# A change to a kernel

A Trainium2 kernel in raw Bass. Each change is traced through the code before it is run; then its result is given, and at the end why.

## The inputs

From the reference program:

~~~python
kernel_name = 'mk_conv_seq_d1_conv_nhwc512_ba675f'
_drawn_inputs = setup_inputs
def setup_inputs(seed: int = 0):
    np.random.seed(seed)
    _w = jnp.asarray
    def _rec_inputs():
        import jax
        import jax.numpy as jnp
        _gk = jax.random.key(seed)
        x = 7.22e-05 + 1 * jax.random.normal(jax.random.fold_in(_gk, 1), (16, 32, 32, 512), jnp.float32)
        return x
    x = _rec_inputs()
    def _L0_conv_setup():
        import jax, jax.numpy as jnp
        import numpy as np
        GROUPS = 32
        EPS = 1e-05
        HEAD_DIM = 64
        def group_norm(x, gamma, beta):
            B, L, C = x.shape
            g = x.reshape(B, L, GROUPS, C // GROUPS)
            mean = g.mean(axis=(1, 3), keepdims=True)
            var = g.var(axis=(1, 3), keepdims=True)
            g = (g - mean) * jax.lax.rsqrt(var + EPS)
            return g.reshape(B, L, C) * gamma + beta
        key = jax.random.key(seed)
        ks = jax.random.split(key, 4)
        B, H, W, C = (16, 32, 32, 512)
        x = jax.random.normal(ks[0], (B, H, W, C), dtype=jnp.float32)
        timesteps = jax.random.randint(ks[1], (B,), 0, 1000)
        gamma = jnp.ones((C,), jnp.float32)
        beta = jnp.zeros((C,), jnp.float32)
        w_qkv = jax.random.normal(ks[2], (C, 3 * C), dtype=jnp.float32) * (1.0 / np.sqrt(C))
        b_qkv = jnp.zeros((3 * C,), jnp.float32)
        w_out = jax.random.normal(ks[3], (C, C), dtype=jnp.float32) * (1.0 / np.sqrt(C))
        b_out = jnp.zeros((C,), jnp.float32)
        return {'x': x, 'timesteps': timesteps, 'gamma': gamma, 'beta': beta, 'w_qkv': w_qkv, 'b_qkv': b_qkv, 'w_out': w_out, 'b_out': b_out}
    _L0_conv_all = _L0_conv_setup()
    _L0_conv_in = {k: v for k, v in _L0_conv_all.items() if k in ('timesteps', 'gamma', 'beta', 'w_qkv', 'b_qkv', 'w_out', 'b_out', )}
    del _L0_conv_all
    return {
        "x": x,
        "L0_conv_timesteps": _L0_conv_in["timesteps"],
        "L0_conv_gamma": _L0_conv_in["gamma"],
        "L0_conv_beta": _L0_conv_in["beta"],
        "L0_conv_w_qkv": _L0_conv_in["w_qkv"],
        "L0_conv_b_qkv": _L0_conv_in["b_qkv"],
        "L0_conv_w_out": _L0_conv_in["w_out"],
        "L0_conv_b_out": _L0_conv_in["b_out"],
    }
def setup_inputs(seed=0):
    import zlib
    import numpy as np
    out = dict(_drawn_inputs(seed))
    spreads = {'L0_conv_gamma': (1.0, 0.2),
     'L0_conv_beta': (0.0, 0.1),
     'L0_conv_b_qkv': (0.0, 0.1),
     'L0_conv_b_out': (0.0, 0.1)}
    factors = {}
    for name, (base, spread) in spreads.items():
        noise = np.random.default_rng([zlib.crc32(name.encode()), seed]).standard_normal(out[name].shape)
        drawn = base * np.exp(spread * noise) if base else spread * noise
        out[name] = jnp.asarray(drawn.astype(out[name].dtype))
    for name, factor in factors.items():
        out[name] = (out[name] * factor).astype(out[name].dtype)
    return out
~~~

## The kernel

This version passes the check below. Parts that the changes do not touch are left out, as marked.

~~~python
from contextlib import ExitStack
import concourse.bass as bass
from concourse import mybir
F32 = mybir.dt.float32
F32R = mybir.dt.float32r
ALU = mybir.AluOpType
ACT = mybir.ActivationFunctionType
AX_X = mybir.AxisListType.X
P = 128
BATCH, HH, WW, C = 16, 32, 32, 512
L = HH * WW
D = 64
NH = C // D
NPAIR = NH // 2
CT = C // P
TT = L // P
HALF = 512
NHALF = L // HALF
GROUPS = 32
GC = C // GROUPS
EPS = 1e-5
SCALE = 1.0 / 8.0
STEPS = NH * TT
LAG = 2
NSLOT = 4
NRES = 4
QK_ORDER = [(1, 0), (1, 1), (0, 0), (0, 1)]
QK_ITEMS = len(QK_ORDER)
PV_COST, PART_COST = 0.9, 0.86
COST = {"x": 0.5, "group_mean": 0.1, "group_var": 0.1, "qk": 0.86, "v": 3.5, "max": 0.2, "max_row": 0.2,
        "denominator": 1.8, "reciprocal_row": 0.2, "out": 3.5}
READ = {"x": 0.8, "group_mean": 0.3, "group_var": 0.3, "qk": 3.5, "v": 1.5, "max": 0.8, "max_row": 0.4,
        "denominator": 0.4, "reciprocal_row": 0.4, "out": 0.8}
NO_BANK = ("qk_part", "statistics", "scale", "normalize")
def of_next(job):
    kind, n = job[0], job[1]
    return kind in ("qk", "qk_part") and (n == 0 or job[1:4] in EARLY) or kind in ("max", "max_row") and n < 2
EARLY = [(1, *QK_ORDER[0])]
def whole_qk(job):
    return [("qk_part", *job, ct) for ct in range(CT - 1)] + [("qk", *job)]
def schedule(prepare_next):
    ahead = [[] for _ in range(STEPS + 1)]
    behind = [[] for _ in range(STEPS + 1)]
    def project(jobs, start):
        for i, job in enumerate(jobs):
            entries = whole_qk(job)
            behind[start + 2 * i] += entries[:2]
            behind[start + 2 * i + 1] += entries[2:]
    def maxima(h, steps):
        for qt, s in enumerate(steps):
            ahead[s].append(("max", h, qt, 0))
            behind[s].insert(0, ("max", h, qt, 1))
    def qk_jobs(pair):
        return [(pair, *item) for item in QK_ORDER]
    for pair in range(1, NPAIR):
        jobs = [job for job in qk_jobs(pair) if job not in EARLY]
        project(jobs, 0 if pair == 1 else 16 * pair - 18)
    if prepare_next:
        for tt in range(TT):
            behind[38 + tt].append(("x", tt))
        for i in range(CT):
            behind[38 + TT // 2 + i].append(("statistics", i, 0))
        for i in range(CT):
            behind[38 + TT + i // 2].append(("statistics", i, 1))
        behind[48].append(("group_mean",))
        behind[49].append(("group_var",))
        behind[50].append(("scale",))
        for i in range(CT):
            behind[50 + i // 2].append(("normalize", i))
        project(qk_jobs(0), 52)
        maxima(0, range(59, 64))
    for h in range(2, NH):
        at = 8 * (h - 1) - 2
        maxima(h, range(at, at + 8))
        behind[at + 8].append(("max_row", h))
    for h in range(NH - 1):
        behind[8 * h + 9].append(("denominator", h))
        behind[8 * h + 10].append(("reciprocal_row", h))
    tail = ahead[STEPS]
    if prepare_next:
        max0 = [("max", 0, qt, i) for qt in range(5, TT) for i in range(NHALF)]
        max1 = [("max", 1, qt, i) for qt in range(TT) for i in range(NHALF)]
        tail += [("v", 0), *max0[:2], ("v", 1), ("denominator", NH - 1), *max0[2:4], ("v", 2)]
        tail += [("reciprocal_row", NH - 1), *max0[4:], *whole_qk(EARLY[0]), ("max_row", 0)]
        for tt in range(TT):
            tail += [("out", tt), *max1[2 * tt:2 * tt + 2]]
        tail += [("v", 3), ("max_row", 1)] + [("v", tt) for tt in range(4, TT)]
    else:
        tail += [("denominator", NH - 1), ("reciprocal_row", NH - 1)] + [("out", tt) for tt in range(TT)]
    return ahead, behind
def first_schedule():
    jobs = [("x", tt) for tt in range(TT)] + [("statistics", ct, i) for i in range(NHALF) for ct in range(CT)]
    jobs += [("group_mean",), ("group_var",), ("scale",)] + [("normalize", ct) for ct in range(CT)]
    for item in QK_ORDER:
        jobs += whole_qk((0, *item))
    jobs += [("max", 0, qt, half) for qt in range(TT) for half in range(NHALF)] + [("max_row", 0)]
    for job in EARLY:
        jobs += whole_qk(job)
    jobs += [("max", 1, qt, half) for qt in range(TT) for half in range(NHALF)] + [("max_row", 1)]
    return [jobs + [("v", tt) for tt in range(TT)]], [[]]
class Jobs:
    def __init__(self, schedule):
        self.ahead, self.behind = schedule
        self.bank, self.no, self.total = {}, {}, [0, 0]
        now, free, held = 0.0, [0.0, 0.0], None
        for a, b in zip(self.ahead, self.behind):
            now += PV_COST
            for n, job in enumerate(a + b):
                if n == len(a):
                    now += PV_COST
                part = job[0] == "qk_part"
                whole = ("qk", *job[1:4]) if part else job
                if job[0] in NO_BANK and not part:
                    continue
                if whole not in self.bank:
                    bank = 0 if free[0] <= free[1] else 1
                    if held is not None:
                        bank = 1 - held
                    self.bank[whole], self.no[whole] = bank, self.total[bank]
                    self.total[bank] += 1
                bank = self.bank[whole]
                now = max(now, free[bank]) + (PART_COST if part else COST[job[0]])
                if job[0] in ("qk", "qk_part"):
                    held = bank if part else None
                if not part:
                    free[bank] = now + READ[job[0]]
FIRST = Jobs(first_schedule())
LOOP = Jobs(schedule(True))
LAST = Jobs(schedule(False))
class Body:
    def __init__(self, b, prepares, jobs, loops):
        self.b = b
        self.prepares = prepares
        self.jobs, self.loops = jobs, loops
    def bank(self, job):
        return self.jobs.bank[("qk", *job[1:4]) if job[0] == "qk_part" else job]
    def before(self, bank):
        return 0 if self.loops is None else self.loops * LOOP.total[bank] + FIRST.total[bank]
    def free(self, job):
        return self.before(self.bank(job)) + self.jobs.no[job]
    def done(self, job):
        return self.before(self.bank(job)) + (self.jobs.no[job] + 1)
def build(nc, x, gamma, beta, w_qkv, b_qkv, w_out, b_out, out):
    x_flat = x.rearrange("b h w c -> (b h w c)")
    out_flat = out.rearrange("b h w c -> (b h w c)")
    with ExitStack() as ctx:
        def sb(name, shape, dt=F32):
            return ctx.enter_context(nc.sbuf_tensor(name, shape, dt))
        def ps(name, shape):
            return ctx.enter_context(nc.psum_tensor(name, shape, F32))
        def sem(name):
            return ctx.enter_context(nc.semaphore(name))
        wqkv = sb("wqkv", [P, CT, 3 * C])
        wout = sb("wout", [P, CT, C])
# ... lines 155 to 164 left out
        xn = sb("xn", [P, CT, L])
# ... lines 166 to 174 left out
        mul = sb("mul", [P, CT])
        off = sb("off", [P, CT])
# ... lines 177 to 192 left out
        o_cat = sb("o_cat", [P, NPAIR, L])
        recip_dram = nc.dram_tensor("recip_dram", [2, TT, P], F32, kind="Internal").ap()
        def res(tt):
            return prob[:, (tt % NRES) // 2, (tt % 2) * HALF:(tt % 2 + 1) * HALF]
        scores = ps("scores", [P, 2, L])
        pv = ps("pv", [P, L])
        spare = ps("spare", [P, 2, HALF])
# ... lines 200 to 202 left out
        s_x_load = [sem(f"s_x_load{i}") for i in range(2)]
        s_stat = sem("s_stat")
        s_rstd = sem("s_rstd")
        s_xn = sem("s_xn")
        s_filled = [sem(f"s_filled{i}") for i in range(2)]
        s_taken = [sem(f"s_taken{i}") for i in range(2)]
        s_qk_hi = sem("s_qk_hi")
# ... lines 210 to 225 left out
        s_o_norm = sem("s_o_norm")
# ... lines 227 to 229 left out
        NLOAD = 16 * (2 * CT + 2 + 2 * 2 + 2)
        NCONST = 4
        NSTAT = 7
        NSUM = TT - 1
        first = Body(None, 0, FIRST, None)
        last = Body(BATCH - 1, None, LAST, BATCH - 1)
        def looped(b):
            return Body(b, b + 1, LOOP, b)
        def half(i):
            return slice(i * HALF, (i + 1) * HALF)
        def tile(i):
            return slice(i * P, (i + 1) * P)
        def tokens(dram, start):
            return dram[bass.ds(start, P * C)].rearrange("(p c) -> p c", c=C)
        def image_of(body, job):
            return body.prepares if of_next(job) else body.b
        def last_of_banks(body, jobs):
            return [[job for job in jobs if body.bank(job) == i][-1] for i in range(2)
                    if any(body.bank(job) == i for job in jobs)]
        def qk_hi_value(body, job):
            _, pair, which, i = job
            return image_of(body, job) * (NPAIR * QK_ITEMS) + (QK_ITEMS * pair + QK_ORDER.index((which, i)) + 1)
        def divided_at(s):
            return s // TT - 2 if s % TT == 0 and s >= 2 * TT else None
# ... lines 254 to 256 left out
            def early(value):
                return value if isinstance(value, int) else sp.snap(value)
            def start_of(n, tt):
                return early(n * (L * C) + tt * P * C)
            def load_x(body, tt):
                n = body.prepares
                start = start_of(n, tt)
                if tt >= 2:
                    job = ("x", tt - 2)
                    sp.wait_ge(s_taken[body.bank(job)], body.done(job))
                elif body is not first:
                    sp.wait_ge(s_v_hi, n * TT)
                sp.dma_start(xt[:, tt % 2, :], tokens(x_flat, start)).then_inc(s_x_load[tt % 2], 16)
            def second_hi(body, job):
                _, pair, which, i = job
                slots = slice(2 * pair % NSLOT, 2 * pair % NSLOT + 2)
                sp.wait_ge(s_qk_hi, qk_hi_value(body, job))
                sp.dma_start((q_twin[D:P, slots, half(i)], k_aug[0:D, slots, half(i)])[which].bitcast(F32),
                             (q_twin, k_stack)[which][0:D, slots, half(i)].bitcast(F32)).then_inc(s_second_hi[(which, i) == QK_ORDER[-1]], 16)
            def shift_row(body, job):
                h = job[1]
                sp.wait_ge(s_taken[body.bank(job)], body.done(job))
                sp.dma_start(q_aug[D:D + 1, h % NSLOT, :].bitcast(F32).rearrange("a (t p) -> a t p", p=P),
                             neg_max[:, :].bitcast(F32)
                             ).then_inc(s_shift, 16)
            def recip_rows(body, job):
                h = job[1]
                rows = slice(D * (h % 2), D * (h % 2) + D)
                sp.wait_ge(s_taken[body.bank(job)], body.done(job))
                sp.dma_start(recip_dram[h % 2, :, :], recip_t[:, :]).then_inc(s_recip_row, 16)
                sp.wait_ge(s_recip_row, body.b * (16 * NH) + 16 * (h + 1))
                sp.dma_start(side[rows, :],
                             recip_dram[h % 2, :, :].rearrange("(a t) p -> a (t p)", a=1).broadcast_to([D, L])
                             ).then_inc(s_recip_all[h % 2], 16)
# ... lines 291 to 302 left out
            def store(body, job):
                tt = job[1]
                start = start_of(body.b, tt)
                sp.wait_ge(s_taken[body.bank(job)], body.done(job))
                sp.dma_start(tokens(out_flat, start), res(tt)).then_inc(s_store[tt % NRES], 16)
            def run(body):
                if body is not last:
                    load_x(body, 0)
                    load_x(body, 1)
                for s, (ahead, behind) in enumerate(zip(body.jobs.ahead, body.jobs.behind)):
                    if s == STEPS:
                        for tt in range(NRES):
                            load_res(body, tt)
                    for job in ahead + behind:
                        if job[0] == "x" and job[1] + 2 < TT:
                            load_x(body, job[1] + 2)
                        if job[0] == "qk":
                            second_hi(body, job)
                        if job[0] == "max_row":
                            shift_row(body, job)
                        if job[0] == "reciprocal_row":
                            recip_rows(body, job)
                        if job[0] == "out":
                            store(body, job)
                            if job[1] + NRES < TT:
                                load_res(body, job[1] + NRES)
# ... lines 329 to 346 left out
                sp.wait_ge(s_store[i], BATCH * 32)
        @block.tensor
        def _(pe):
            def project(job, bank, ct):
                pair, which, i = job[1:4]
                return pe.matmul(bank, wqkv[:, ct, which * C + pair * P:which * C + (pair + 1) * P],
                                 xn[:, ct, half(i)], start=(ct == 0), stop=(ct == CT - 1), skip_group_check=True)
            def do(body, job):
                kind = job[0]
                if kind in NO_BANK and kind != "qk_part":
                    return
                if kind == "qk_part":
                    whole = ("qk", *job[1:4])
                    bank = spare[:, body.bank(whole), :]
                    if job[4] == 0:
                        if not (body is first and body.jobs.no[whole] == 0):
                            pe.wait_ge(s_taken[body.bank(whole)], body.free(whole))
                        if job[1] == 0:
                            pe.wait_ge(s_xn, body.prepares * CT + CT)
                    project(whole, bank, job[4])
                    return
                if kind == "qk":
                    project(job, spare[:, body.bank(job), :], CT - 1).then_inc(s_filled[body.bank(job)], 1)
                    return
                bank = spare[:, body.bank(job), :]
                if not (body is first and body.jobs.no[job] == 0):
                    pe.wait_ge(s_taken[body.bank(job)], body.free(job))
                if kind == "x":
                    tt = job[1]
                    pe.wait_ge(s_x_load[tt % 2], body.prepares * (8 * TT) + 16 * (tt // 2 + 1))
                    for ct in range(CT):
                        mm = pe.transpose(bank[:, tile(ct)], xt[:, tt % 2, tile(ct)], ident[:, :])
                elif kind == "group_mean":
                    pe.wait_ge(s_stat, body.prepares * NSTAT + 2)
                    mm = pe.matmul(bank[:, 0:2 * CT], group[:, :], chan[:, :, :].rearrange("p t s -> p (t s)"),
                                   start=True, stop=True)
                elif kind == "group_var":
                    pe.wait_ge(s_stat, body.prepares * NSTAT + 4)
                    mm = pe.matmul(bank[:, 0:CT], group[:, :], dev2[:, :], start=True, stop=True)
                elif kind == "v":
                    for ct in range(CT):
                        mm = pe.matmul(bank, xn[:, ct, tile(job[1])], wqkv[:, ct, 2 * C:3 * C],
                                       start=(ct == 0), stop=(ct == CT - 1))
                elif kind == "max":
                    _, h, qt, i = job
                    if h % 2 == 0 and qt % (TT // 2) == 0 and i == 0:
# ... lines 393 to 396 left out
                        if other:
                            pe.wait_ge(s_taken[body.bank(other[-1])], body.done(other[-1]))
                        count = 16 if late else 16 * (QK_ITEMS - 1)
                        pe.wait_ge(s_second_hi[late], (image_of(body, job) * NPAIR + (h // 2 + 1)) * count)
# ... lines 401 to 412 left out
                elif kind == "reciprocal_row":
                    pe.wait_ge(s_o, body.b * NH + (job[1] + 1))
                    made = ("denominator", job[1])
                    if body.bank(made) != body.bank(job):
                        pe.wait_ge(s_taken[body.bank(made)], body.done(made))
                    mm = pe.transpose(bank[0:TT, 0:P], recip[:, :], ident[:, :])
                elif kind == "out":
                    if job[1] == 0:
                        pe.wait_ge(s_o_norm, body.b * NH + NH)
                    for ct in range(CT):
                        mm = pe.matmul(bank, o_cat[:, ct, tile(job[1])], wout[:, ct, :],
                                       start=(ct == 0), stop=(ct == CT - 1))
                mm.then_inc(s_filled[body.bank(job)], 1)
            def step_scores(b, s):
                h, kt = s // TT, s % TT
                slot = h % NSLOT
                if kt == 0:
                    pe.wait_ge(s_shift, b * (16 * NH) + 16 * (h + 1))
                if s >= 2:
                    pe.wait_ge(s_exp, b * STEPS + (s - 1))
                for i in range(NHALF):
                    pe.matmul(scores[:, s % 2, half(i)], k_stack[:, slot, tile(kt)], q_twin[:, slot, half(i)],
                              start=True, stop=False)
                for i in range(NHALF):
                    mm = pe.matmul(scores[:, s % 2, half(i)], k_aug[:, slot, tile(kt)], q_aug[:, slot, half(i)],
                                   start=False, stop=True)
                mm.then_inc(s_scores, 1)
            def step_pv(b, s):
                h, kt = s // TT, s % TT
                if kt == 0 and h > 0:
                    pe.wait_ge(s_o, b * NH + h)
                v = v_stack[:, kt, h // 2, 2 * (h % 2):2 * (h % 2) + 2, :].rearrange("p a d -> p (a d)")
                pe.wait_ge(s_hi, b * STEPS + (s + 1))
                for i in range(NHALF):
                    pe.matmul(pv[:, half(i)], v, prob_hi[:, s % 2, half(i)], start=(kt == 0), stop=False)
                pe.wait_ge(s_lo, b * STEPS + (s + 1))
                for i in range(NHALF):
                    mm = pe.matmul(pv[:, half(i)], v, prob_lo[:, s % 2, half(i)], start=False,
                                   stop=(kt == TT - 1))
                mm.then_inc(s_pv, 1)
            def run(body):
                for bank in range(2):
                    pe.wait_ge(s_taken[bank], body.before(bank))
                for s, (ahead, behind) in enumerate(zip(body.jobs.ahead, body.jobs.behind)):
                    if s < STEPS:
                        step_scores(body.b, s)
                    if s == STEPS:
                        pe.wait_ge(s_exp, body.b * STEPS + STEPS)
                    for n, job in enumerate(ahead):
                        if s == STEPS and n < LAG:
                            step_pv(body.b, s - LAG + n)
                        do(body, job)
                    if LAG <= s < STEPS:
                        step_pv(body.b, s - LAG)
                    for job in behind:
                        do(body, job)
# ... lines 469 to 471 left out
            for ct in range(CT):
                mm = pe.matmul(pv[:, half(0)], side[:, tile(ct)], wout[:, ct, :],
                               start=(ct == 0), stop=(ct == CT - 1))
            mm.then_inc(s_bias_ps, 1)
            for job in FIRST.ahead[0]:
                do(first, job)
# ... lines 478 to 481 left out
        def _(act):
            def do(body, job):
                kind = job[0]
                if kind in NO_BANK:
                    return
                bank = spare[:, body.bank(job), :]
                taken = s_taken[body.bank(job)]
                if kind in ("x", "qk", "v", "max_row", "reciprocal_row"):
                    act.wait_ge(s_filled[body.bank(job)], body.done(job))
                if kind == "x":
                    act.activation(xn[:, :, tile(job[1])], bank.rearrange("p (t c) -> p t c", t=CT), ACT.Copy
                                   ).then_inc(taken, 1)
                if kind == "qk":
                    _, pair, which, i = job
                    for e in range(2):
                        rows = slice(D * e, D * e + D)
                        hi = act.activation((q_twin, k_stack)[which][0:D, (2 * pair + e) % NSLOT, half(i)],
                                            bank[rows, :], ACT.Identity, bias=bqk[rows, which, pair:pair + 1])
                    hi.then_inc(s_qk_hi, 1)
                if kind == "v":
                    act.activation(v_stack[:, job[1], :, 0::3, :],
                                   bank.rearrange("p (a e d) -> p a e d", e=2, d=D), ACT.Copy).then_inc(s_v_hi, 1)
                if kind == "max_row":
                    h = job[1]
                    if not (body is first and h == 0):
                        act.wait_ge(s_shift, image_of(body, job) * (16 * NH) + 16 * h)
                    act.activation(neg_max[:, :], bank[0:TT, 0:P], ACT.Copy, scale=-1.0).then_inc(taken, 1)
                if kind == "reciprocal_row":
                    if job[1] > 0:
                        act.wait_ge(s_recip_row, body.b * (16 * NH) + 16 * job[1])
                    act.activation(recip_t[:, :], bank[0:TT, 0:P], ACT.Copy).then_inc(taken, 1)
            def step_exp(b, s):
                act.wait_ge(s_scores, b * STEPS + (s + 1))
                if s >= 2:
                    h, kt = (s - 2) // TT, (s - 2) % TT
                    act.wait_ge(s_lo, b * STEPS + (s - 1))
                    act.wait_ge(s_sum, b * (NH * NSUM) + NSUM * h + max(kt, 1))
                act.activation(prob[:, s % 2, :], scores[:, s % 2, :], ACT.Exp, scale=SCALE).then_inc(s_exp, 1)
            def step_hi(b, s):
                act.wait_ge(s_exp, b * STEPS + (s + 1))
                if s >= 2:
                    act.wait_ge(s_pv, b * STEPS + (s - 1))
                act.activation(prob_hi[:, s % 2, :], prob[:, s % 2, :], ACT.Copy).then_inc(s_hi, 1)
            def take_o_low(b, h):
                act.wait_ge(s_pv, b * STEPS + TT * (h + 1))
                if h >= 2:
                    act.wait_ge(s_o_norm, b * NH + (h - 1))
                to, frm = D * (h % 2), D * (1 - h % 2)
                act.activation(side[to:to + D, :], pv[frm:frm + D, :], ACT.Copy).then_inc(s_o_low, 1)
            def run(body):
                for s, (ahead, behind) in enumerate(zip(body.jobs.ahead, body.jobs.behind)):
                    if s < STEPS:
                        step_exp(body.b, s)
                        if s > TT and (s - LAG + 1) % TT == 0:
                            take_o_low(body.b, (s - LAG + 1) // TT - 1)
                        step_hi(body.b, s)
                    else:
                        take_o_low(body.b, NH - 1)
                    for job in ahead + behind:
                        do(body, job)
                if body is not last:
                    for i in range(NRES):
                        act.wait_ge(s_store[i], body.b * 32 + 32)
            act.wait_ge(s_load, NLOAD)
            for job in FIRST.ahead[0]:
                do(first, job)
# ... lines 548 to 551 left out
        def _(dve):
            def do(body, job):
                kind, n = job[0], body.prepares
                if kind not in NO_BANK:
                    bank = spare[:, body.bank(job), :]
                    taken = s_taken[body.bank(job)]
                if kind in ("group_mean", "group_var", "max", "denominator", "out"):
                    dve.wait_ge(s_filled[body.bank(job)], body.done(job))
                if kind == "statistics":
                    _, ct, i = job
# ... lines 562 to 579 left out
                if kind == "group_var":
                    dve.scalar_tensor_tensor(out=gvar[:, :], in0=bank[:, 0:CT], scalar=EPS, in1=grp[:, :, 1],
                                             op0=ALU.add, op1=ALU.add).then_inc(taken, 1)
                if kind == "scale":
                    dve.wait_ge(s_rstd, n + 1)
                    dve.tensor_tensor(mul[:, :], rstd[:, :], gamma_c[:, :], ALU.mult).then_inc(s_stat, 1)
                    dve.wait_ge(s_stat, n * NSTAT + 5)
                    dve.tensor_tensor(moff[:, :], grp[:, :, 0], mul[:, :], ALU.mult).then_inc(s_stat, 1)
                    dve.wait_ge(s_stat, n * NSTAT + 6)
                    dve.tensor_tensor(off[:, :], beta_c[:, :], moff[:, :], ALU.subtract).then_inc(s_stat, 1)
                if kind == "normalize":
                    ct = job[1]
                    if ct == 0:
                        dve.wait_ge(s_stat, n * NSTAT + 7)
                    dve.tensor_scalar(xn[:, ct, :], xn[:, ct, :], mul[:, ct:ct + 1], off[:, ct:ct + 1],
                                      ALU.mult, ALU.add).then_inc(s_xn, 1)
                if kind == "qk":
                    _, pair, which, i = job
                    dve.wait_ge(s_qk_hi, qk_hi_value(body, job))
# ... lines 599 to 627 left out
            def step_lo(b, s):
                dve.wait_ge(s_hi, b * STEPS + (s + 1))
                if s >= 2:
                    dve.wait_ge(s_pv, b * STEPS + (s - 1))
                dve.tensor_tensor(prob_lo[:, s % 2, :], prob[:, s % 2, :], prob_hi[:, s % 2, :], ALU.subtract
                                  ).then_inc(s_lo, 1)
            def add_o(b, h):
                rows = slice(D * (h % 2), D * (h % 2) + D)
                dve.wait_ge(s_o_low, b * NH + (h + 1))
                dve.tensor_tensor(o_cat[rows, h // 2, :], pv[rows, :], side[rows, :], ALU.add).then_inc(s_o, 1)
            def run(body):
                for s, (ahead, behind) in enumerate(zip(body.jobs.ahead, body.jobs.behind)):
                    if s == STEPS:
                        add_o(body.b, NH - 1)
                        for job in ahead:
                            do(body, job)
                        break
                    for job in ahead + behind:
                        if job[0] == "max":
                            do(body, job)
                    if s < STEPS:
                        if s > TT and (s - LAG + 1) % TT == 0:
                            add_o(body.b, (s - LAG + 1) // TT - 1)
                        step_lo(body.b, s)
                    for job in ahead + behind:
                        if job[0] != "max":
                            do(body, job)
            dve.memset(ones[:, :], 1.0).then_inc(s_const, 1)
            dve.memset(k_aug[D:D + 1, :, :].bitcast(F32), 1.0).then_inc(s_const, 1)
            dve.memset(side[:, half(1)], 1.0).then_inc(s_bias, 1)
            dve.wait_ge(s_load, NLOAD)
            dve.wait_ge(s_bias, 1)
# ... lines 660 to 670 left out
        def _(pool):
            def do(body, s, job):
                kind, b = job[0], body.b
                if kind == "group_var":
                    pool.wait_ge(s_taken[body.bank(job)], body.done(job))
                    pool.tensor_tensor(rstd[:, :], gvar[:, :], power[:, :], ALU.pow).then_inc(s_rstd, 1)
                if kind == "reciprocal_row" and job[1] == NH - 1:
                    divide(b, s, NH - 1)
                if kind == "out":
                    tt = job[1]
                    pool.wait_ge(s_res[tt % NRES], b * 32 + 16 * (tt // NRES + 1))
                    pool.tensor_tensor(res(tt), res(tt), bias_all[:, :], ALU.add).then_inc(s_res_bias, 1)
            def divide(b, s, h):
                rows = slice(D * (h % 2), D * (h % 2) + D)
                pool.wait_ge(s_sum, b * (NH * NSUM) + NSUM * (s // TT) + s % TT)
                pool.wait_ge(s_o, b * NH + (h + 1))
                pool.wait_ge(s_recip_all[h % 2], b * (8 * NH) + 16 * (h // 2 + 1))
                pool.tensor_tensor(o_cat[rows, h // 2, :], o_cat[rows, h // 2, :], side[rows, :], ALU.mult
                                   ).then_inc(s_o_norm, 1)
                pool.wait_ge(s_o_norm, b * NH + (h + 1))
            def step_sum(b, s):
                h, kt = s // TT, s % TT
                total = key_sum[:, h % 2, :]
                pool.wait_ge(s_exp, b * STEPS + (s + 1))
                if kt == 1:
                    if h >= 2:
                        pool.wait_ge(s_recip_row, b * (16 * NH) + 16 * (h - 1))
                    pool.tensor_tensor(total, prob[:, 0, :], prob[:, 1, :], ALU.add).then_inc(s_sum, 1)
                else:
                    pool.wait_ge(s_sum, b * (NH * NSUM) + NSUM * h + (kt - 1))
                    pool.tensor_tensor(total, total, prob[:, s % 2, :], ALU.add).then_inc(s_sum, 1)
            def run(body):
                for s, (ahead, behind) in enumerate(zip(body.jobs.ahead, body.jobs.behind)):
                    if s < STEPS and s % TT:
                        step_sum(body.b, s)
                    if divided_at(s) is not None:
                        divide(body.b, s, divided_at(s))
                    for job in ahead + behind:
                        do(body, s, job)
            pool.memset(ident[:, :], 0.0).then_inc(s_build, 1)
            pool.memset(group[:, :], 1.0 / GC).then_inc(s_build, 1)
            pool.memset(power[:, :], -0.5).then_inc(s_build, 1)
            pool.wait_ge(s_build, 3)
            pool.affine_select(out=ident[:, :], in_=ident[:, :], compare_op=ALU.not_equal, fill=1.0, base=0,
                               pattern=[[-1, P]], channel_multiplier=1).then_inc(s_const, 1)
            blocks = group[:, :].rearrange("p (g c) -> p g c", c=GC)
            pool.affine_select(out=blocks, in_=blocks, compare_op=ALU.is_ge, fill=0.0, base=0,
                               pattern=[[-GC, P // GC], [0, GC]], channel_multiplier=1).then_inc(s_build, 1)
            pool.wait_ge(s_build, 4)
            pool.affine_select(out=blocks, in_=blocks, compare_op=ALU.is_ge, fill=0.0, base=GC - 1,
                               pattern=[[GC, P // GC], [0, GC]], channel_multiplier=-1).then_inc(s_const, 1)
            pool.wait_ge(s_bias, 6)
            for job in FIRST.ahead[0]:
                do(first, 0, job)
            with pool.Fori(0, BATCH - 1) as b:
                run(looped(b))
            run(last)
_INS = {"x": "x", "L0_conv_gamma": "gamma", "L0_conv_beta": "beta", "L0_conv_w_qkv": "w_qkv",
        "L0_conv_b_qkv": "b_qkv", "L0_conv_w_out": "w_out", "L0_conv_b_out": "b_out"}
def kernel(**inputs):
# ... lines 731 to 735 left out
    for name, arg in _INS.items():
        a = np.ascontiguousarray(inputs[name])
        arrays[f"in_{arg}"] = a
        args[arg] = nc.dram_tensor(f"in_{arg}", a.shape, mybir.dt.from_np(a.dtype), kind="ExternalInput").ap()
    out = nc.dram_tensor("out_0", (BATCH, HH, WW, C), F32, kind="ExternalOutput").ap()
# ... lines 741 to 744 left out
~~~

## The check

Each version is built for the chip and then run in the instruction-level simulator with its race detector on. The run must end, and the outputs must be finite and agree with the reference within bounds. A version can fail by a data race, a semaphore race, a deadlock, NaN or inf, wrong values, a read of memory that it has not written, or a refusal by the build. The simulator fills memory that was never written with NaN and refuses most reads of bytes that still belong to an earlier tile.

## Change 1, to the kernel above

~~~diff
--- before.py
+++ after.py
@@ -26,101 +26,117 @@
 NRES = 4
 QK_ORDER = [(1, 0), (1, 1), (0, 0), (0, 1)]
 QK_ITEMS = len(QK_ORDER)
-PV_COST, PART_COST = 0.9, 0.86
-COST = {"x": 0.5, "group_mean": 0.1, "group_var": 0.1, "qk": 0.86, "v": 3.5, "max": 0.2, "max_row": 0.2,
-        "denominator": 1.8, "reciprocal_row": 0.2, "out": 3.5}
-READ = {"x": 0.8, "group_mean": 0.3, "group_var": 0.3, "qk": 3.5, "v": 1.5, "max": 0.8, "max_row": 0.4,
+EARLY = [(1, *QK_ORDER[0])]
+BIG = ("qk", "v", "out")
+NO_BANK = ("statistics", "scale", "normalize")
+STEP_COST, PART_COST = 0.9, 0.9
+COST = {"x": 0.5, "group_mean": 0.1, "group_var": 0.1, "max": 0.2, "max_row": 0.2, "denominator": 1.8,
+        "reciprocal_row": 0.2, "qk": PART_COST, "v": PART_COST, "out": PART_COST}
+READ = {"x": 0.8, "group_mean": 0.3, "group_var": 0.3, "qk": 3.3, "v": 1.5, "max": 0.8, "max_row": 0.4,
         "denominator": 0.4, "reciprocal_row": 0.4, "out": 0.8}
-NO_BANK = ("qk_part", "statistics", "scale", "normalize")
 def of_next(job):
     kind, n = job[0], job[1]
-    return kind in ("qk", "qk_part") and (n == 0 or job[1:4] in EARLY) or kind in ("max", "max_row") and n < 2
-EARLY = [(1, *QK_ORDER[0])]
-def whole_qk(job):
-    return [("qk_part", *job, ct) for ct in range(CT - 1)] + [("qk", *job)]
+    return kind == "qk" and (n == 0 or job[1:4] in EARLY) or kind in ("max", "max_row") and n < 2
+def whole(job, inside=()):
+    parts = [("part", job, ct) for ct in range(CT - 1)]
+    return [parts[0], *inside[:1], parts[1], parts[2], *inside[1:], job]
 def schedule(prepare_next):
     ahead = [[] for _ in range(STEPS + 1)]
     behind = [[] for _ in range(STEPS + 1)]
+    second = set()
     def project(jobs, start):
         for i, job in enumerate(jobs):
-            entries = whole_qk(job)
+            entries = whole(job)
             behind[start + 2 * i] += entries[:2]
             behind[start + 2 * i + 1] += entries[2:]
+            second.add(start + 2 * i + 1)
     def maxima(h, steps):
         for qt, s in enumerate(steps):
-            ahead[s].append(("max", h, qt, 0))
-            behind[s].insert(0, ("max", h, qt, 1))
+            job0, job1 = ("max", h, qt, 0), ("max", h, qt, 1)
+            if s in second:
+                behind[s] = [job0, *behind[s], job1]
+            else:
+                ahead[s].append(job0)
+                behind[s].append(job1)
     def qk_jobs(pair):
-        return [(pair, *item) for item in QK_ORDER]
+        return [("qk", pair, *item) for item in QK_ORDER]
     for pair in range(1, NPAIR):
-        jobs = [job for job in qk_jobs(pair) if job not in EARLY]
-        project(jobs, 0 if pair == 1 else 16 * pair - 18)
+        project([job for job in qk_jobs(pair) if job[1:] not in EARLY], 0 if pair == 1 else 16 * pair - 18)
     if prepare_next:
-        for tt in range(TT):
-            behind[38 + tt].append(("x", tt))
-        for i in range(CT):
-            behind[38 + TT // 2 + i].append(("statistics", i, 0))
-        for i in range(CT):
-            behind[38 + TT + i // 2].append(("statistics", i, 1))
-        behind[48].append(("group_mean",))
-        behind[49].append(("group_var",))
-        behind[50].append(("scale",))
-        for i in range(CT):
-            behind[50 + i // 2].append(("normalize", i))
         project(qk_jobs(0), 52)
         maxima(0, range(59, 64))
     for h in range(2, NH):
         at = 8 * (h - 1) - 2
         maxima(h, range(at, at + 8))
         behind[at + 8].append(("max_row", h))
+    if prepare_next:
+        for tt in range(TT):
+            behind[37 + tt].append(("x", tt))
+        for i in range(CT):
+            behind[37 + TT // 2 + i].append(("statistics", i, 0))
+        for i in range(CT):
+            behind[37 + TT + i // 2].append(("statistics", i, 1))
+        behind[47].append(("group_mean",))
+        behind[48].append(("group_var",))
+        behind[49].append(("scale",))
+        for i in range(CT):
+            behind[50 + i // 2].append(("normalize", i))
     for h in range(NH - 1):
         behind[8 * h + 9].append(("denominator", h))
         behind[8 * h + 10].append(("reciprocal_row", h))
     tail = ahead[STEPS]
     if prepare_next:
-        max0 = [("max", 0, qt, i) for qt in range(5, TT) for i in range(NHALF)]
-        max1 = [("max", 1, qt, i) for qt in range(TT) for i in range(NHALF)]
-        tail += [("v", 0), *max0[:2], ("v", 1), ("denominator", NH - 1), *max0[2:4], ("v", 2)]
-        tail += [("reciprocal_row", NH - 1), *max0[4:], *whole_qk(EARLY[0]), ("max_row", 0)]
+        def pair_of_max(h, qt):
+            return [("max", h, qt, i) for i in range(NHALF)]
+        tail += whole(("v", 0)) + whole(("v", 1), pair_of_max(0, 5)) + [("denominator", NH - 1)]
+        tail += whole(("v", 2), pair_of_max(0, 6)) + [("reciprocal_row", NH - 1)]
+        tail += whole(("v", 3), pair_of_max(0, 7)) + whole(("qk", *EARLY[0])) + [("max_row", 0)]
+        tail += whole(("v", 4))
         for tt in range(TT):
-            tail += [("out", tt), *max1[2 * tt:2 * tt + 2]]
-        tail += [("v", 3), ("max_row", 1)] + [("v", tt) for tt in range(4, TT)]
+            tail += whole(("out", tt), pair_of_max(1, tt))
+        tail += [("max_row", 1)]
+        for tt in range(5, TT):
+            tail += whole(("v", tt))
     else:
-        tail += [("denominator", NH - 1), ("reciprocal_row", NH - 1)] + [("out", tt) for tt in range(TT)]
+        tail += [("denominator", NH - 1), ("reciprocal_row", NH - 1)]
+        for tt in range(TT):
+            tail += whole(("out", tt))
     return ahead, behind
 def first_schedule():
     jobs = [("x", tt) for tt in range(TT)] + [("statistics", ct, i) for i in range(NHALF) for ct in range(CT)]
     jobs += [("group_mean",), ("group_var",), ("scale",)] + [("normalize", ct) for ct in range(CT)]
     for item in QK_ORDER:
-        jobs += whole_qk((0, *item))
-    jobs += [("max", 0, qt, half) for qt in range(TT) for half in range(NHALF)] + [("max_row", 0)]
-    for job in EARLY:
-        jobs += whole_qk(job)
-    jobs += [("max", 1, qt, half) for qt in range(TT) for half in range(NHALF)] + [("max_row", 1)]
-    return [jobs + [("v", tt) for tt in range(TT)]], [[]]
+        jobs += whole(("qk", 0, *item))
+    for h in range(2):
+        for tt in range(TT):
+            inside = [("max", h, tt, i) for i in range(NHALF)]
+            jobs += whole(("v", tt), inside) if h == 0 else inside
+        jobs += [("max_row", h)]
+        if h == 0:
+            for item in EARLY:
+                jobs += whole(("qk", *item))
+    return [jobs], [[]]
 class Jobs:
     def __init__(self, schedule):
         self.ahead, self.behind = schedule
         self.bank, self.no, self.total = {}, {}, [0, 0]
         now, free, held = 0.0, [0.0, 0.0], None
         for a, b in zip(self.ahead, self.behind):
-            now += PV_COST
-            for n, job in enumerate(a + b):
+            now += STEP_COST
+            for n, entry in enumerate(a + b):
                 if n == len(a):
-                    now += PV_COST
-                part = job[0] == "qk_part"
-                whole = ("qk", *job[1:4]) if part else job
-                if job[0] in NO_BANK and not part:
+                    now += STEP_COST
+                if entry[0] in NO_BANK:
                     continue
-                if whole not in self.bank:
-                    bank = 0 if free[0] <= free[1] else 1
-                    if held is not None:
-                        bank = 1 - held
-                    self.bank[whole], self.no[whole] = bank, self.total[bank]
+                part = entry[0] == "part"
+                job = entry[1] if part else entry
+                if job not in self.bank:
+                    bank = 1 - held if held is not None else 0 if free[0] <= free[1] else 1
+                    self.bank[job], self.no[job] = bank, self.total[bank]
                     self.total[bank] += 1
-                bank = self.bank[whole]
+                bank = self.bank[job]
                 now = max(now, free[bank]) + (PART_COST if part else COST[job[0]])
-                if job[0] in ("qk", "qk_part"):
+                if job[0] in BIG:
                     held = bank if part else None
                 if not part:
                     free[bank] = now + READ[job[0]]
@@ -133,7 +149,7 @@
         self.prepares = prepares
         self.jobs, self.loops = jobs, loops
     def bank(self, job):
-        return self.jobs.bank[("qk", *job[1:4]) if job[0] == "qk_part" else job]
+        return self.jobs.bank[job[1] if job[0] == "part" else job]
     def before(self, bank):
         return 0 if self.loops is None else self.loops * LOOP.total[bank] + FIRST.total[bank]
     def free(self, job):
@@ -203,7 +219,7 @@
         s_x_load = [sem(f"s_x_load{i}") for i in range(2)]
         s_stat = sem("s_stat")
         s_rstd = sem("s_rstd")
-        s_xn = sem("s_xn")
+        s_xn = [sem(f"s_xn{i}") for i in range(2)]
         s_filled = [sem(f"s_filled{i}") for i in range(2)]
         s_taken = [sem(f"s_taken{i}") for i in range(2)]
         s_qk_hi = sem("s_qk_hi")
@@ -347,30 +363,43 @@
                 sp.wait_ge(s_store[i], BATCH * 32)
         @block.tensor
         def _(pe):
-            def project(job, bank, ct):
-                pair, which, i = job[1:4]
-                return pe.matmul(bank, wqkv[:, ct, which * C + pair * P:which * C + (pair + 1) * P],
-                                 xn[:, ct, half(i)], start=(ct == 0), stop=(ct == CT - 1), skip_group_check=True)
+            def big(body, job, ct):
+                kind, n = job[0], job[1]
+                bank = spare[:, body.bank(job), :]
+                if kind == "qk":
+                    _, pair, which, i = job
+                    stationary = wqkv[:, ct, which * C + pair * P:which * C + (pair + 1) * P]
+                    moving = xn[:, ct, half(i)]
+                elif kind == "v":
+                    stationary, moving = xn[:, ct, tile(n)], wqkv[:, ct, 2 * C:3 * C]
+                else:
+                    stationary, moving = o_cat[:, ct, tile(n)], wout[:, ct, :]
+                mm = pe.matmul(bank, stationary, moving, start=(ct == 0), stop=(ct == CT - 1), skip_group_check=True)
+                if ct == CT - 1:
+                    mm.then_inc(s_filled[body.bank(job)], 1)
+            def wait_free(body, job):
+                if not (body is first and body.jobs.no[job] == 0):
+                    pe.wait_ge(s_taken[body.bank(job)], body.free(job))
             def do(body, job):
                 kind = job[0]
-                if kind in NO_BANK and kind != "qk_part":
+                if kind in NO_BANK:
                     return
-                if kind == "qk_part":
-                    whole = ("qk", *job[1:4])
-                    bank = spare[:, body.bank(whole), :]
-                    if job[4] == 0:
-                        if not (body is first and body.jobs.no[whole] == 0):
-                            pe.wait_ge(s_taken[body.bank(whole)], body.free(whole))
-                        if job[1] == 0:
-                            pe.wait_ge(s_xn, body.prepares * CT + CT)
-                    project(whole, bank, job[4])
+                if kind in BIG:
+                    big(body, job, CT - 1)
                     return
-                if kind == "qk":
-                    project(job, spare[:, body.bank(job), :], CT - 1).then_inc(s_filled[body.bank(job)], 1)
+                if kind == "part":
+                    _, job, ct = job
+                    if ct == 0:
+                        wait_free(body, job)
+                        if job[:2] == ("qk", 0):
+                            for i in range(2):
+                                pe.wait_ge(s_xn[i], body.prepares * (CT // 2) + CT // 2)
+                        if job == ("out", 0):
+                            pe.wait_ge(s_o_norm, body.b * NH + NH)
+                    big(body, job, ct)
                     return
                 bank = spare[:, body.bank(job), :]
-                if not (body is first and body.jobs.no[job] == 0):
-                    pe.wait_ge(s_taken[body.bank(job)], body.free(job))
+                wait_free(body, job)
                 if kind == "x":
                     tt = job[1]
                     pe.wait_ge(s_x_load[tt % 2], body.prepares * (8 * TT) + 16 * (tt // 2 + 1))
@@ -383,10 +412,6 @@
                 elif kind == "group_var":
                     pe.wait_ge(s_stat, body.prepares * NSTAT + 4)
                     mm = pe.matmul(bank[:, 0:CT], group[:, :], dev2[:, :], start=True, stop=True)
-                elif kind == "v":
-                    for ct in range(CT):
-                        mm = pe.matmul(bank, xn[:, ct, tile(job[1])], wqkv[:, ct, 2 * C:3 * C],
-                                       start=(ct == 0), stop=(ct == CT - 1))
                 elif kind == "max":
                     _, h, qt, i = job
                     if h % 2 == 0 and qt % (TT // 2) == 0 and i == 0:
@@ -416,12 +441,6 @@
                     if body.bank(made) != body.bank(job):
                         pe.wait_ge(s_taken[body.bank(made)], body.done(made))
                     mm = pe.transpose(bank[0:TT, 0:P], recip[:, :], ident[:, :])
-                elif kind == "out":
-                    if job[1] == 0:
-                        pe.wait_ge(s_o_norm, body.b * NH + NH)
-                    for ct in range(CT):
-                        mm = pe.matmul(bank, o_cat[:, ct, tile(job[1])], wout[:, ct, :],
-                                       start=(ct == 0), stop=(ct == CT - 1))
                 mm.then_inc(s_filled[body.bank(job)], 1)
             def step_scores(b, s):
                 h, kt = s // TT, s % TT
@@ -451,6 +470,7 @@
                                    stop=(kt == TT - 1))
                 mm.then_inc(s_pv, 1)
             def run(body):
+                last_pv = (0, 1) if body is last else (0, CT)
                 for bank in range(2):
                     pe.wait_ge(s_taken[bank], body.before(bank))
                 for s, (ahead, behind) in enumerate(zip(body.jobs.ahead, body.jobs.behind)):
@@ -459,8 +479,8 @@
                     if s == STEPS:
                         pe.wait_ge(s_exp, body.b * STEPS + STEPS)
                     for n, job in enumerate(ahead):
-                        if s == STEPS and n < LAG:
-                            step_pv(body.b, s - LAG + n)
+                        if s == STEPS and n in last_pv:
+                            step_pv(body.b, s - LAG + last_pv.index(n))
                         do(body, job)
                     if LAG <= s < STEPS:
                         step_pv(body.b, s - LAG)
@@ -482,7 +502,13 @@
         def _(act):
             def do(body, job):
                 kind = job[0]
-                if kind in NO_BANK:
+                if kind == "normalize" and job[1] % 2 == 1:
+                    ct = job[1]
+                    if ct == 1:
+                        act.wait_ge(s_stat, body.prepares * NSTAT + 7)
+                    act.activation(xn[:, ct, :], xn[:, ct, :], ACT.Identity, bias=off[:, ct:ct + 1],
+                                   scale=mul[:, ct:ct + 1]).then_inc(s_xn[1], 1)
+                if kind in NO_BANK or kind == "part":
                     return
                 bank = spare[:, body.bank(job), :]
                 taken = s_taken[body.bank(job)]
@@ -552,6 +578,8 @@
         def _(dve):
             def do(body, job):
                 kind, n = job[0], body.prepares
+                if kind == "part":
+                    return
                 if kind not in NO_BANK:
                     bank = spare[:, body.bank(job), :]
                     taken = s_taken[body.bank(job)]
@@ -587,12 +615,12 @@
                     dve.tensor_tensor(moff[:, :], grp[:, :, 0], mul[:, :], ALU.mult).then_inc(s_stat, 1)
                     dve.wait_ge(s_stat, n * NSTAT + 6)
                     dve.tensor_tensor(off[:, :], beta_c[:, :], moff[:, :], ALU.subtract).then_inc(s_stat, 1)
-                if kind == "normalize":
+                if kind == "normalize" and job[1] % 2 == 0:
                     ct = job[1]
                     if ct == 0:
                         dve.wait_ge(s_stat, n * NSTAT + 7)
                     dve.tensor_scalar(xn[:, ct, :], xn[:, ct, :], mul[:, ct:ct + 1], off[:, ct:ct + 1],
-                                      ALU.mult, ALU.add).then_inc(s_xn, 1)
+                                      ALU.mult, ALU.add).then_inc(s_xn[0], 1)
                 if kind == "qk":
                     _, pair, which, i = job
                     dve.wait_ge(s_qk_hi, qk_hi_value(body, job))
@@ -636,21 +664,25 @@
                 dve.wait_ge(s_o_low, b * NH + (h + 1))
                 dve.tensor_tensor(o_cat[rows, h // 2, :], pv[rows, :], side[rows, :], ALU.add).then_inc(s_o, 1)
             def run(body):
+                late = []
                 for s, (ahead, behind) in enumerate(zip(body.jobs.ahead, body.jobs.behind)):
                     if s == STEPS:
+                        for job in late:
+                            do(body, job)
                         add_o(body.b, NH - 1)
                         for job in ahead:
                             do(body, job)
                         break
+                    early = ahead + behind[:[job[0] for job in behind + [("part",)]].index("part")]
+                    early = [job for job in early if job[0] == "max"]
+                    for job in early[:1] + late + early[1:]:
+                        do(body, job)
+                    if s > TT and (s - LAG + 1) % TT == 0:
+                        add_o(body.b, (s - LAG + 1) // TT - 1)
+                    step_lo(body.b, s)
+                    late = [job for job in behind if job[0] == "qk"]
                     for job in ahead + behind:
-                        if job[0] == "max":
-                            do(body, job)
-                    if s < STEPS:
-                        if s > TT and (s - LAG + 1) % TT == 0:
-                            add_o(body.b, (s - LAG + 1) // TT - 1)
-                        step_lo(body.b, s)
-                    for job in ahead + behind:
-                        if job[0] != "max":
+                        if job not in early + late:
                             do(body, job)
             dve.memset(ones[:, :], 1.0).then_inc(s_const, 1)
             dve.memset(k_aug[D:D + 1, :, :].bitcast(F32), 1.0).then_inc(s_const, 1)
~~~

### Trace

1. The hunks in order.
- Constants and schedule: `qk_part` becomes `("part", job, ct)` for qk, v and out. `READ["qk"]` becomes 3.3. Max placement changes. x, statistics and group jobs move one step earlier. Tail and first list interleave v/out with max.
- `Jobs`: bank choice now holds a bank for any BIG job.
- `s_xn` becomes two semaphores.
- PE: `big`, `wait_free`, part handling; the separate v and out branches go.
- PE run: the last `step_pv` sits before n = 4 instead of n = 1.
- ACT: takes odd `normalize`.
- DVE: even `normalize` only; qk is taken one step later (`late`), some maxima after `step_lo`.

2. Can a half-finished group in a spare bank be cleared by another job? `held = bank if part else None` is set at each part. A max does not touch `held`, so a new job gets `1 - held`. For `whole(("v", 1), ...)`: part0 in bank X, max in 1-X, part1, part2, max in 1-X, final in X. The `start=(ct == 0)` clears only X. In steps 14 and 15 the sequence is max0, part0, part1, max_row 2, max1, then max0, part2, qk. Everything between goes to the other bank. Banks are held exclusively, so `no` in first-appearance order equals fill order, and `free`/`done` stay right.

3. Removed waits. The old `out` wait on `s_o_norm` is now at `if job == ("out", 0)` in ct 0. The `s_taken` wait is in `wait_free`, on part 0 of v, out and qk. The `s_xn` wait covers `job[:2] == ("qk", 0)` for both semaphores, with `prepares * 2 + 2`. Each engine adds 2 per image (ct 0, 2 and ct 1, 3). The counts agree: image 0 gives 2, image 1 gives 4, image 15 gives 32.

4. ACT normalize. `xn[:, ct, :]` is SBUF fp32, with [P,1] `bias` and `scale`; the Trainium skill (ScalarE: Activation LUTs) gives func(scale*in+bias) with per-partition pointers, so the operands are legal. `mul` is written at stat 5 and `off` at stat 7; ACT waits `NSTAT + 7`. Earlier x copies are ACT's own writes. Are they complete? The statistics that lead to stat 7 read those tiles on DVE, so completion reaches ACT through `s_stat`. ct = 3 has no wait of its own but follows ct = 1 on the same queue. Next image's `mul` write comes after PE waited for `s_xn[1]`, filled a bank and DVE waited for that fill. Ordered.

5. x moved to step 37, where pair 3's last projection still reads xn. `behind[37]` becomes [max0, part2, qk, max1, x0]. The projection is ahead of the transpose on PE, whose matmuls complete in program order, and ACT writes xn only after `s_filled` of x0. Tiles 0..3 come at 37..40 and statistics half 0 at 41..44; tiles 4..7 at 41..44 and half 1 at 45, 46; group_mean 47, group_var 48, scale 49, normalize 50 and 51, first projection 52. Nothing precedes its data.

6. The dangerous part: DVE takes qk one step late, after `early[:1]`. If PE puts anything after qk in the same step, or the next step's first max, into the qk bank A, PE waits for a take that DVE does only after that max: a deadlock. The steps that finish a qk are 1, 3, 5, 15..21 odd, 31..37 odd, 53..59 odd. Let t be the model time at the qk end; A is free at t+3.3.
- Step 15: max0 ended at t-1.8, so B is free at t-1.0. max1 takes B, free t+1.0. Step 16 ahead max: B. Then B is free at 2.1, so part0 at 2.2 picks B and max1 goes to A; DVE has done `early[:1]` and takes qk next, so that wait ends.
- Step 17 (and 33) also has a denominator: B, now = 1.0+1.8 = 2.8, free 3.2. Step 18's max compares 3.2 with 3.3 and picks B. Narrow, but deterministic. part0 then takes A (3.3 against 4.7); its qk take follows the early max.
- Step 5: qk ends at 21.6 in bank 0 (free 24.9); bank 1 is free at 17.7, so step 6's max takes bank 1.
- Step 37: max1 B 1.0, x0 ends 1.5, free 2.3; step 38's max picks B.
- Step 53: no ahead max at 54. max_row 7 may wait in A, but `early` is empty and DVE takes qk at once.
- Step 57: denominator in B (free 2.2); step 58 part0 B, reciprocal_row A, again with `early` empty.
- Step 59: max1 in the non-qk bank, free 1.0; step 60's max picks it as well.
- LAST lacks x at 37; B is free at 1.0.
No cycle here.

7. Does the first max of a new pair need the late qk? Its waiting lines are partly left out. The printed count is `16 * (QK_ITEMS - 1)` unless late. The old step 59 ran ahead max (0,0) before the fourth qk of that step, so qt = 0 needs only the first three. The third is issued two steps before the fourth: step 35 for pair 3, taken in 36, max at 38; step 57 for pair 0, taken in 58, max at 59. qt = 4 comes at 42 and 63, after the fourth's take at 38 and 60. Closed on the printed part.

8. DVE order against PE order. Step 17 PE: max0, part2, qk, max1, denominator. DVE: max0, add_o, step_lo, max1, denominator, then qk in 18. `add_o` at 17 needs `s_pv` of step 15, which PE issues before behind jobs. `step_lo(17)` needs `s_hi(17)`, whose ACT wait is step 15's `s_pv`. Step 22: both maxima early, with max_row 3 between on PE; ACT takes max_row after `step_hi(22)`, which needs only pv of step 20. No circular wait. Step 63 leaves no late qk.

9. max1 now follows max_row of the previous head in 14, 22, 30, 38, 46. The row-max buffer lines are left out. max0 of the new head already preceded max_row and both maxima formerly did, so the new order only relaxes that hazard.

10. Tail. n = 0..3 is v0, n = 4 opens v1. `step_pv(62)` precedes n = 0 and `step_pv(63)` precedes n = 4. ACT begins with `take_o_low`, waiting for pv 63; PE reaches it after only v0's parts in one bank, whose previous user is taken in step 63. The next need of v0's bank is max (0,5,0), after pv 63. DVE: add_o, v0, max, max, v1, matching PE's fill order. v0 overwrites `v_stack` tile 0, last read at step 56; tile 7 is written by v7 much later. In the last body `(0, 1)` precedes denominator and reciprocal_row; reciprocal_row needs `s_o`, and pv 63 is issued before it.

11. First list: v0's part0 is open while max (0,0,0) waits for `s_second_hi`; SP supplies that from finished qk jobs. All eight v jobs are present, so `s_v_hi` reaches 8 before `load_x` of image 1. The body start waits for `before(bank)`, which includes every v and max take. Hidden load_res is not judged; SP's printed order of stores and loads is unchanged.

12. Weighing. No fault was found. The riskiest change is the late qk take with banks picked by a cost model; the 3.2 against 3.3 comparison at steps 17 and 33 closes it via `bank = 1 - held if held is not None else 0 if free[0] <= free[1] else 1`. The remaining doubt lies in the left-out max and max_row waits. The forecast is a pass.

Verdict before the run: it passes the check (chance of passing: 84 in 100).

### Result

The version passed the check.

## Why change 1 passed

A near version failed with a semaphore race:

~~~text
SemaphoreRace: PE (I-646) waits for semaphore $114 s_second_hi0 >= 48, which can be met by SP (I-83) (incremented it to 16), SP (I-85) (incremented it to 32), SP (I-87) (incremented it to 48) and also by SP (I-85) (incremented it to 32), SP (I-87) (incremented it to 48), SP (I-91) (incremented it to 64): on hardware the wait may pass after either.
~~~

From that version to this one:

~~~diff
--- before.py
+++ after.py
@@ -106,6 +106,6 @@
     jobs = [("x", tt) for tt in range(TT)] + [("statistics", ct, i) for i in range(NHALF) for ct in range(CT)]
     jobs += [("group_mean",), ("group_var",), ("scale",)] + [("normalize", ct) for ct in range(CT)]
-    for item in [(0, *item) for item in QK_ORDER] + EARLY:
-        jobs += whole(("qk", *item))
+    for item in QK_ORDER:
+        jobs += whole(("qk", 0, *item))
     for h in range(2):
         for tt in range(TT):
@@ -113,4 +113,7 @@
             jobs += whole(("v", tt), inside) if h == 0 else inside
         jobs += [("max_row", h)]
+        if h == 0:
+            for item in EARLY:
+                jobs += whole(("qk", *item))
     return [jobs], [[]]
 class Jobs:
@@ -673,5 +676,5 @@
                     early = ahead + behind[:[job[0] for job in behind + [("part",)]].index("part")]
                     early = [job for job in early if job[0] == "max"]
-                    for job in early + late:
+                    for job in early[:1] + late + early[1:]:
                         do(body, job)
                     if s > TT and (s - LAG + 1) % TT == 0:
~~~

The place most easily broken is the first list, where `EARLY`'s projection could move ahead of head 0's maxima. Its `second_hi` DMA increments `s_second_hi[0]`, since only `QK_ORDER[-1]` uses index 1. Before head 0's first max PE waits for (0 · NPAIR + 1) · 16 · (QK_ITEMS - 1) = 48, meant for three DMAs of pair 0.

In the near version `[(0, *item) for item in QK_ORDER] + EARLY` put the fourth DMA on that semaphore in flight before the wait. The message shows it: I-83, I-85, I-87 reach 48, but so may I-85, I-87, I-91, while I-83's copy may not have landed. I-91 is `EARLY`'s DMA: it is the fourth on `s_second_hi[0]` and brings the count to 64.

Here `if h == 0: for item in EARLY` follows `("max_row", 0)`. PE passes the 48 wait before issuing `EARLY`'s matmuls, ACT fills from them, and SP starts the DMA only after `sp.wait_ge(s_qk_hi, ...)`. The earlier passing kernel had the same order. In the loop, `EARLY` sits in the tail, after the step 59 wait.

The rule comes from the message, and the Trainium skill (DMA: Bandwidth & Descriptors) agrees: DMAs in flight on one semaphore can fill each other's count. The `early[:1] + late` edit is not named by the message; its effect alone was not run.

On a chip. No chip run of this version is shown, and a pass in the simulator leaves that open.

The trace in hindsight. The pass was reached, but the risk the near version exposes was not examined. Steps 7 and 11 asked whether the `s_second_hi` waits can be met, not whether a fourth DMA on the same semaphore could meet them. "SP supplies that from finished qk jobs" closes only a deadlock.

Steps 2, 6, 8 and 10 did the deciding work on banks and engine order. A recount confirms 21.6, 24.9 and 17.7 at step 5, and 3.2 against 3.3 at step 18.

Steps 7, 9 and 12 lean on left-out max and max_row lines. The pass settles those doubts for the simulator only.

To carry over. When jobs that end in DMAs on a shared semaphore are reordered, check for each wait that every later DMA on that semaphore starts only after the wait has passed or after the DMAs that the wait counts have completed, besides checking that the count is reachable.
